# A change to a kernel

A Trainium2 kernel in raw Bass. Each change is traced through the code before it is run; then its result is given, and at the end why.

## The kernel

This version passes the check below. Parts that the changes do not touch are left out, as marked.

~~~python
from contextlib import ExitStack
import concourse.bass as bass
from concourse import mybir
F32 = mybir.dt.float32
BF16 = mybir.dt.bfloat16
U8 = mybir.dt.uint8
FP8 = mybir.dt.float8e4
I32 = mybir.dt.int32
U16 = mybir.dt.uint16
ALU = mybir.AluOpType
ACT = mybir.ActivationFunctionType
AX = mybir.AxisListType.X
P = 128
N = 6250
F = 64
E = 206250
NB = -(-N // P)
NP = NB * P
LAST = N - (NB - 1) * P
TT = -(-E // P)
TF = 1620
EP = P * TF
LAYERS = 4
NTYPES = 8
CH = 27
NCH = TF // CH
OR = 4
PB = 9
NBK = CH // PB
TC = 108
LO = 112
H1 = 7
H2 = 8
HI = H1 * H2
# ... lines 35 to 39 left out
KCOL = -(-NREC // P)
# ... lines 41 to 47 left out
EVERY = PART // 4
# ... lines 49 to 54 stand in the diff
ONE_FP8 = 56.0
TOP = 87.0
CAP = 1.0e38
# ... lines 58 to 68 left out
def gnn(nc, x_in, src, dst, etype, eweight, conv_W, conv_b, att_W, conv_nw, conv_nb, hid_W, hid_b, hid_nw, hid_nb,
        head_w, head_b, tail_w, tail_b, rel_w, W1_root, W1_rel, b1, W2_root, W2_rel, b2, out):
    with ExitStack() as ctx:
        def sb(name, shape, dt=F32):
            return ctx.enter_context(nc.sbuf_tensor(name, shape, dt))
        def sem(name):
            return ctx.enter_context(nc.semaphore(name))
        def dram(name, shape, dt=F32):
            return nc.dram_tensor(name, shape, dt, kind="Internal").ap()
        src_pad = dram("src_pad", (EP,), I32)
        dst_pad = dram("dst_pad", (EP,), I32)
        ety_pad = dram("ety_pad", (EP,), I32)
        ew_pad = dram("ew_pad", (EP,))
        digit_rows = dram("digit_rows", (3, TF, P), U8)
        onehots = dram("onehots", (NCH, P, CH * P), U8)
        heads_d = dram("heads_d", (EP, 1))
        scans_d = dram("scans_d", (EP, 1))
        rowptr_d = dram("rowptr_d", (LO * HI + 16,))
        x_d = dram("x_d", (NP, F))
        rel_d = dram("rel_d", (P, TF))
        lo_d = dram("lo_d", (EP,), U8)
        hi_d = dram("hi_d", (EP,), U8)
        d16_d = dram("d16_d", (EP,), U16)
# ... lines 92 to 95 left out
        space = sb("space", [P, 41276])
        X = sb("X", [P, NB, F])
        V = sb("V", [P, NB, F])
        arena = space[:, 0:19360]
        flats = space[:, 19360:22600].rearrange("p (a t) -> p a t", a=2)
        cont = space[:, 22600:24220]
        reset = space[:, 24220:25840]
        U = space[:, 25840:34988]
        xT = space[:, 34988:41276]
        ident = sb("ident", [P, P])
        iota_row = sb("iota_row", [P, WIN])
        iota_col = sb("iota_col", [P, 1])
        node_id = sb("node_id", [P, NB])
        ones_row = sb("ones_row", [1, P])
        starts = sb("starts", [P, NB], I32)
        ends = sb("ends", [P, NB], I32)
        heads_at = sb("heads_at", [P, HI], I32)
        table = sb("table", [P, 3, HI], BF16)
        rest = sb("rest", [P, 3, HI])
        spread = sb("spread", [P, HI])
        digit = sb("digit", [P, 1])
        is_lo = sb("is_lo", [P, 1])
        edge_of = sb("edge_of", [P, 2])
        other = sb("other", [P, 3, HI])
        gath = sb("gath", [P, NB])
        small = sb("small", [P, 6, NB])
        lastc = sb("lastc", [P, 1])
        row_a = sb("row_a", [1, P])
        row_b = sb("row_b", [1, P + 1])
        rowc = sb("rowc", [1, 4, P])
        nextc = sb("nextc", [P, 1])
        carry = sb("carry", [P, 1])
        norms = sb("norms", [P, 4, LAYERS, F])
        relw = sb("relw", [P, NTYPES])
# ... lines 130 to 136 left out
        hidT = sb("hidT", [F + 1, LAYERS, F])
        rootT = sb("rootT", [F + 1, 2, F])
        relsT = sb("relsT", [F, 2, F])
# ... lines 140 to 153 left out
        VF = V[:, :, :].rearrange("p j f -> p (j f)")
        SQ = flats[:, :, :].rearrange("p a t -> p (a t)")[:, 0:NB * F].rearrange("p (j f) -> p j f", f=F)
        peF, zF = flats[:, 0, :], flats[:, 1, :]
        junk = VF[:, 1400:1400 + TF]
        relF = reset[:, :]
        def view(at, n, dt=F32):
            v = arena[:, at:at + n]
            return v if dt == F32 else v.bitcast(dt)
        at = 0
# ... lines 163 to 169 stand in the diff
        base_f = view(at, TT)[0:1, :]; at += TT
# ... lines 171 to 177 stand in the diff
        wrow = view(12928, NRB * KC)
        w_keep = view(3456, 3 * NRB * KC // 2, BF16).rearrange("p (t k c) -> p t k c", k=3, c=HC)
        acc = arena[0:F + 1, 0:NP + WIN]
        at = NP + WIN
        A = space[:, at:at + 4 * NB * P].rearrange("p (h a s) -> p h a s", h=2, s=2 * P); at += 4 * NB * P
# ... lines 183 to 198 left out
        at = NP + WIN
# ... lines 200 to 202 left out
        rowsum = view(at, 2 * F).rearrange("p (h f) -> p h f", h=2); at += 2 * F
# ... lines 204 to 219 stand in the diff
        keyhi = share(1920, KCOL * NRB // 2, BF16).rearrange("p (k a) -> p k a", a=NRB)
        at = 1920 + KCOL * NRB // 2
# ... lines 222 to 233 left out
        psum = ctx.enter_context(nc.psum_tensor("psum", [P, 8, 512], F32))
        pb = [psum[:, i, :] for i in range(8)]
        tb = [pb[6], pb[7]]
# ... lines 237 to 239 left out
        low_ready = sem("low_ready"); low_psum = sem("low_psum"); low_copied = sem("low_copied")
        low_stored = sem("low_stored")
        rows_ready = sem("rows_ready")
        w_psum = sem("w_psum")
        bb_psum = sem("bb_psum"); bb_copied = sem("bb_copied")
        tile_row = sem("tile_row"); drows = sem("drows"); rp_ready = sem("rp_ready"); rp_psum = sem("rp_psum")
# ... lines 246 to 253 stand in the diff
        oh_loaded = [sem(f"oh_loaded{h}") for h in range(OR)]
        pick_psum = sem("pick_psum"); pick_read = sem("pick_read"); pick_mul = sem("pick_mul")
        last_ready = sem("last_ready"); row_psum = sem("row_psum"); crow_ready = sem("crow_ready")
# ... lines 257 to 262 left out
        rel_w_ready = sem("rel_w_ready"); x_back = sem("x_back"); dve_ok = sem("dve_ok")
# ... lines 264 to 266 left out
        enc_ready = sem("enc_ready"); enc_stored = sem("enc_stored"); rec_stored = sem("rec_stored")
# ... lines 268 to 280 left out
        cast_act = sem("cast_act"); cast_dve = sem("cast_dve"); applied = sem("applied"); row_ready = sem("row_ready")
# ... lines 282 to 288 stand in the diff
            n = (NB - 1) * P
            return a[0:n, :].rearrange("(j p) f -> p j f", p=P), a[n:N, :]
        @block.sync
        def _(sp):
# ... lines 293 to 311 left out
            with nc.allow_non_contiguous_dma(reason="columns of a few words"):
# ... lines 313 to 322 left out
                for i, (w, b) in enumerate([(head_w, head_b), (tail_w, tail_b)]):
# ... lines 324 to 330 stand in the diff
                sp.dma_start(base_i, dst_pad[0:TT * P].rearrange("(t e) -> t e", e=P)[:, 0:1].rearrange("t a -> a t")).then_inc(tile_row, 16)
            sp.wait_ge(keyz, 1)
            with nc.allow_non_contiguous_dma(reason="the first edge of every chunk"):
                whole_k = NREC // P
# ... lines 335 to 343 stand in the diff
                             digits8[0:TC, k, :].rearrange("t (c e) -> t c e", e=P)).then_inc(low_stored, 16)
            sp.wait_ge(low_stored, 48)
            rows_of = [digit_rows[k].rearrange("(c t) e -> c (t e)", t=CH) for k in range(3)]
            parts_of = [(0, LO), (LO, LO + H2), (LO + H2, P)]
# ... lines 348 to 386 stand in the diff
                        sp.wait_ge(pick_psum, i * OR + (k * NCH - (OR - 1 - h)))
                        sp.sem_inc(sp_ok, 1)
                        sp.dma_start(ohr[:, h, :], onehots[bass.ds(i * OR + h, 1)].rearrange("a p e -> (a p) e")).then_inc(oh_loaded[h], 16)
            def heads_in(n):
                sp.wait_ge(heads_done, ENDS_PER * (n + 1))
                sp.dma_start(zF, heads_d.rearrange("(p t) a -> p (t a)", t=TF)).then_inc(heads_loaded, 16)
            def scan_out(n, tile):
# ... lines 394 to 400 stand in the diff
                    sp.wait_ge(slot_ready, 1)
# ... lines 402 to 412 left out
                if k == 2:
# ... lines 414 to 424 stand in the diff
            scan_out(LAYERS, peF)
# ... lines 426 to 495 left out
        def _(pool):
# ... lines 497 to 504 left out
            nc.gpsimd.iota(other[:, 0, :], pattern=[[1, H1], [0, H2]], base=LO, channel_multiplier=-1,
# ... lines 506 to 511 stand in the diff
                                             in_=dst_pad.rearrange("(t e) -> t e", e=P),
# ... lines 513 to 518 stand in the diff
                                                 in_=spread[0:LO, j:j + 1], in_offset=None).then_inc(heads_done, 16)
# ... lines 520 to 548 left out
        def _(act):
            act.wait_ge(memz, 3)
            for c in range(TF // TC):
                act.wait_ge(low_psum, c + 1)
                nc.scalar.copy(srcR[:, c * P:(c + 1) * P], tb[c % 2][0:TC, 0:P]).then_inc(low_copied, 1)
# ... lines 554 to 571 stand in the diff
                    norm_parts[0] += 1
                    act.wait_ge(square_me, norm_parts[0])
                    nc.scalar.activation(SQ[:, lo:hi, :], V[:, lo:hi, :], ACT.Square, scale=DOWN ** 0.5).then_inc(squared, 1)
                    act.wait_ge(var_ready, norm_parts[0])
# ... lines 576 to 582 stand in the diff
                    act.wait_ge(rec_rows, 16 * NRB)
                    nc.scalar.copy(lo_row.rearrange("p (b e) -> p b e", e=KC), rec_lo).then_inc(lo_rows, 1)
# ... lines 585 to 662 left out
        def _(pe):
# ... lines 664 to 671 left out
            for l in range(2):
                mm = nc.tensor.transpose(pb[4][0:F, 128 + l * F:128 + (l + 1) * F], relsw[:, l, :], ident[0:F, 0:F])
# ... lines 674 to 679 left out
            pe.wait_ge(low_copied, TF // TC)
            pe.wait_ge(rows_ready, 1)
# ... lines 682 to 698 stand in the diff
                    if e or g >= 2:
                        pe.wait_ge(xt_copied, e * NXG + g - 1)
                    for j in range(4 * g, min(4 * g + 4, NB)):
                        mm = nc.tensor.transpose(tb[g % 2][0:F, (j - 4 * g) * P:(j - 4 * g + 1) * P], X[:, j, :], ident[:, :])
                    mm.then_inc(xt_psum, 1)
                pe.wait_ge(xt_copied, (e + 1) * NXG)
            def scalars(k):
                for j in range(HI):
# ... lines 707 to 733 stand in the diff
                pe.wait_ge(crow_ready, n + 1)
                nc.tensor.transpose(tb[1][:, 0:1], row_b[0:1, back:P + back], ident[0:1, 0:1]).then_inc(col_psum, 1)
            def products(n, weights, more=None):
                for g in range(NMG):
                    if g >= 6:
                        pe.wait_ge(mm_read, n * NMG + g - 5)
                    for j in range(8 * g, min(8 * g + 8, NB)):
                        o = pb[g % 6][:, (j - 8 * g) * F:(j - 8 * g + 1) * F]
                        mm = nc.tensor.matmul(o, xT[0:F + 1, j * P:(j + 1) * P], weights, start=True, stop=more is None)
# ... lines 743 to 766 left out
            def weights(n):
                for q in range(NWT):
# ... lines 769 to 774 left out
                    for j in range(4 * q, min(4 * q + 4, NDB)):
                        mm = nc.tensor.transpose(pb[q % 4][:, (j - 4 * q) * P:(j - 4 * q + 1) * P], wrow[:, j * P:(j + 1) * P], ident[:, :])
# ... lines 777 to 785 stand in the diff
# ... lines 786 to 895 left out
            def acc_rows(n):
                pe.wait_ge(summed, (n + 1) * NDB)
                M = F + 1 if n == 0 else F
# ... lines 899 to 918 left out
        def _(dve):
            count = [0]
            def link(ins):
                count[0] += 1
                ins.then_inc(link_done, 1)
                dve.wait_ge(link_done, count[0])
# ... lines 925 to 932 left out
# ... lines 933 to 958 stand in the diff
            link(nc.vector.tensor_copy(tmp.bitcast(I32), whole))
# ... lines 960 to 966 left out
            link(nc.vector.tensor_scalar(whole.bitcast(I32), tmq.bitcast(I32), 3, None, ALU.logical_shift_right))
# ... lines 968 to 973 stand in the diff
            link(nc.vector.tensor_scalar(edge_of[:, 0:1], iota_col[:, :], float(LO), None, ALU.is_ge))
# ... lines 975 to 977 left out
            link(nc.vector.tensor_scalar(edge_of[:, :], edge_of[:, :], BELOW, None, ALU.mult))
# ... lines 979 to 1042 stand in the diff
            def scale_rows(lo, hi):
# ... lines 1044 to 1069 left out
            def layernorm():
                link(nc.vector.tensor_reduce(small[:, 4, :], V[:, :, :], AX, ALU.add))
                link(nc.vector.tensor_scalar(small[:, 4, :], small[:, 4, :], 1.0 / F, None, ALU.mult))
                link(nc.vector.tensor_tensor(V[:, :, :], V[:, :, :], bc(small[:, 4, :], 0, NB), ALU.subtract))
# ... lines 1074 to 1096 stand in the diff
                    return a[:, ::-1] if back else a
# ... lines 1098 to 1146 left out
                        link(ins)
# ... lines 1148 to 1153 stand in the diff
                link(nc.vector.tensor_tensor(fold[:, :], ident[:, 0:F], ident[:, F:P], ALU.add))
# ... lines 1155 to 1177 left out
                nc.vector.tensor_tensor(slot_dst[:, :], slot_id[:, :], run[:, 3, :], ALU.subtract).then_inc(slot_ready, 1)
# ... lines 1179 to 1186 stand in the diff
                nc.vector.tensor_scalar(peF, peF, TOP, None, ALU.min).then_inc(logit_ready, 1)
# ... lines 1188 to 1192 left out
                if k == 1:
# ... lines 1194 to 1196 left out
                    link(nc.vector.tensor_tensor(hi3, rec_dst, half_dst[:, :].unsqueeze(2).to_broadcast([P, NRB, KC]), ALU.not_equal))
# ... lines 1198 to 1203 stand in the diff
                    link(nc.vector.scalar_tensor_tensor(r, n, 0.0, n, ALU.is_equal, ALU.add))
# ... lines 1205 to 1393 left out
~~~

## The check

Each version is built for the chip and then run in the instruction-level simulator with its race detector on. The run must end, and the outputs must be finite and agree with the reference within bounds. A version can fail by a data race, a semaphore race, a deadlock, NaN or inf, wrong values, a read of memory that it has not written, or a refusal by the build. The simulator fills memory that was never written with NaN and refuses most reads of bytes that still belong to an earlier tile. The race detector takes semaphore waits and drains, with what follows from them, as order. Queue order serves between TensorE's matmuls and transposes, except in the row-tile case below; on another engine it does not order a compute instruction's write after an earlier compute instruction's read, whatever the distance. It also counts as data races, when nothing orders them, two engines on one PSUM bank and 32-partition quadrant, reads included; two matmuls from different row tiles of one tiling mode into one bank and quadrant; and two Pool instructions in which different Q7 cores both read or both write the same 16 partitions, the cores being counted from each operand's start partition. A wait on an engine's compute instruction covers its earlier compute instructions. Most reads of SBUF or PSUM bytes last written under another tensor's name are refused, padding included.

## Change 1, to the kernel above

~~~diff
--- before.py
+++ after.py
@@ -49,6 +49,7 @@
 MIXED = (NB - 1) // PART * EVERY + 1
 NWT = -(-NDB // 4)
 NOROW = 100.0
+PHASES = [(1, 5), (5, 10), (10, NCH // OR)]
 CODES = 2 * -(-NDB // 8)
 HALF = (NB // 2 + 1) * P
 FMAX = 3.4028234e38
@@ -163,7 +164,6 @@
         srcFi = view(0, TF, I32)
         dstFi = view(TF, TF, I32)
         srcF = view(2 * TF, TF)
-        etyF = view(3 * TF, TF, I32)
         at = 4 * TF
         base_bc = view(at, TT); at += TT
         base_i = view(at, TT, I32)[0:1, :]; at += TT
@@ -171,7 +171,10 @@
         digits8 = view(at, 3 * (TF // TC) * P // 4, U8).rearrange("p (k x) -> p k x", k=3); at += 3 * (TF // TC) * P // 4
         assert at <= 19360
         srcR = VF[0:TC, 0:(TF // TC) * P]
-        dig = [xT[0:TC, i * (TF // TC) * P:(i + 1) * (TF // TC) * P] for i in range(3)]
+        dig = [arena[0:TC, at + i * (TF // TC) * P:at + (i + 1) * (TF // TC) * P] for i in range(3)]
+        bcast = view(at + TT, OR * CH * P // 4, U8).rearrange("p (h e) -> p h e", h=OR)
+        dstrows = view(0, NB * P, I32)
+        assert at + TT + OR * CH * P // 4 <= 19360 and at + 3 * (TF // TC) * P <= 19360
         recs = view(3456, NRB * KC)
         lo_row = view(8192, NRB * KC // 2, BF16)
         hi_row = view(10560, NRB * KC // 2, BF16)
@@ -204,16 +207,18 @@
         pieces = space[:, at:at + 3 * NB * F // 2].bitcast(BF16).rearrange("p (k x) -> p k x", k=3); at += 3 * NB * F // 2
         left = arena[:, 0:NB * F]
         assert at <= 23148
-        dstrows = xT[:, 0:NB * P].bitcast(I32)
+        etyI = view(3456, TF, I32)
+        rel_of = view(3456 + TF, TF)
+        rel_sum = view(3456 + 2 * TF, TF)
         def share(at, n, dt=F32):
             v = U[:, at:at + n]
             return v if dt == F32 else v.bitcast(dt)
-        ohb = share(0, CH * P // 2, U8).rearrange("p (h e) -> p h e", h=2)
-        bcast = share(1920, CH * P // 2, U8).rearrange("p (h e) -> p h e", h=2)
+        ohb = share(0, OR * CH * P // 4, U8).rearrange("p (h e) -> p h e", h=OR)
         ohr = view(0, OR * CH * P // 4, U8).rearrange("p (h e) -> p h e", h=OR)
         rowbox = share(3840, 3 * P).rearrange("p (h e) -> p h e", h=3)
         lo8 = share(6780, TF // 4, U8)
         padi = share(8400, P, I32)[0:16, :]
+        signs = share(4224, TT)
         hi8 = share(6780 + TF // 4, TF // 4, U8)
         d16 = share(6780 + TF // 2, TF // 2, U16)
         keylo = share(6780, KCOL * P // 2, BF16).rearrange("p (k a) -> p k a", a=P)
@@ -246,8 +251,9 @@
         rp_copied = sem("rp_copied"); rp_stored = sem("rp_stored"); rp_loaded = sem("rp_loaded")
         en_psum = sem("en_psum"); idx_ready_n = sem("idx_ready_n")
         tile_saved = sem("tile_saved")
-        bc_loaded = [sem("bc_loaded0"), sem("bc_loaded1")]
-        oh_made = sem("oh_made"); oh_saved = [sem("oh_saved0"), sem("oh_saved1")]
+        bc_loaded = [sem(f"bc_loaded{h}") for h in range(OR)]
+        oh_made = sem("oh_made"); oh_saved = [sem(f"oh_saved{h}") for h in range(OR)]
+        xt_init = sem("xt_init"); heads_found = sem("heads_found"); ety_loaded = sem("ety_loaded")
         x_ready = sem("x_ready"); xt_psum = sem("xt_psum"); xt_copied = sem("xt_copied")
         pq_psum = sem("pq_psum"); table_ready = sem("table_ready"); spread_ready = sem("spread_ready")
         heads_done = sem("heads_done"); heads_loaded = sem("heads_loaded"); heads_zero = sem("heads_zero")
@@ -282,7 +288,7 @@
         place_ready = sem("place_ready"); placed = sem("placed"); merged = sem("merged")
         NXG = -(-NB // 4)
         NMG = -(-NB // 8)
-        NLOAD = 29
+        NLOAD = 28
         ENDS_PER = 16 * HI
         block = ctx.enter_context(nc.Block())
         def node_dram(a):
@@ -324,7 +330,7 @@
                     sp.dma_start(uv[0:F, LAYERS, i:i + 1], w.unsqueeze(1)).then_inc(loaded, 16)
                     sp.dma_start(uv[F:F + 1, LAYERS, i:i + 1], b.unsqueeze(1)).then_inc(loaded, 16)
                 sp.wait_ge(padded, 16 * 10)
-                for tile, pad in ((srcFi, src_pad), (dstFi, dst_pad), (etyF, ety_pad)):
+                for tile, pad in ((srcFi, src_pad), (dstFi, dst_pad)):
                     sp.dma_start(tile, pad.rearrange("(p t) -> p t", t=TF)).then_inc(loaded, 16)
                 sp.dma_start(prevc[1:P, :], dst_pad.rearrange("(p t) -> p t", t=TF)[0:P - 1, TF - 1:TF]).then_inc(loaded, 16)
             with nc.allow_non_contiguous_dma(reason="the first edge of every tile"):
@@ -335,9 +341,6 @@
                 first_dst = dst_pad.rearrange("(c e) -> c e", e=KC)[:, 0:1]
                 sp.dma_start(keyd[:, 0:whole_k], first_dst[0:whole_k * P, :].rearrange("(k q) a -> q (k a)", q=P)).then_inc(key_loaded, 16)
                 sp.dma_start(keyd[0:NREC - whole_k * P, whole_k:KCOL], first_dst[whole_k * P:NREC, :]).then_inc(key_loaded, 16)
-            sp.wait_ge(enc_ready, 3)
-            for tile, full in ((lo8, lo_d), (hi8, hi_d), (d16, d16_d)):
-                sp.dma_start(full.rearrange("(p t) -> p t", t=TF), tile).then_inc(enc_stored, 16)
             for k in range(3):
                 sp.wait_ge(digits_ready, k + 1)
                 sp.dma_start(digit_rows[k].rearrange("(c t) e -> t c e", t=TC),
@@ -348,39 +351,33 @@
             def digits_in(h, chunk):
                 for k, (lo, hi) in enumerate(parts_of):
                     sp.dma_start(bcast[lo:hi, h, :], rows_of[k][chunk, :].rearrange("a e -> (a e)").partition_broadcast(hi - lo)).then_inc(bc_loaded[h], 16)
-            for h in range(2):
+            for h in range(OR):
                 digits_in(h, slice(h, h + 1))
-            with sp.Fori(1, NCH // 2) as i:
-                for h in range(2):
-                    sp.wait_ge(oh_made, i * 2 + (h - 1))
+            sp.wait_ge(enc_ready, 3)
+            for tile, full in ((lo8, lo_d), (hi8, hi_d), (d16, d16_d)):
+                sp.dma_start(full.rearrange("(p t) -> p t", t=TF), tile).then_inc(enc_stored, 16)
+            sp.wait_ge(next_ready, 1)
+            sp.dma_start(nextc[0:P - 1, :], cont[1:P, 0:1]).then_inc(next_loaded, 16)
+            sp.wait_ge(heads_zero, 1)
+            sp.dma_start(heads_d.rearrange("(p t) a -> p (t a)", t=TF), zF).then_inc(heads_loaded, 16)
+            with sp.Fori(1, NCH // OR) as i:
+                for h in range(OR):
+                    sp.wait_ge(oh_made, i * OR + (h + 1 - OR))
                     sp.sem_inc(sp_ok, 1)
-                    sp.dma_start(onehots[bass.ds(i * 2 + (h - 2), 1)].rearrange("a p e -> (a p) e"), ohb[:, h, :]).then_inc(oh_saved[h], 16)
-                    digits_in(h, bass.ds(i * 2 + h, 1))
-            for h in range(2):
-                sp.wait_ge(oh_made, NCH - 1 + h)
-                sp.dma_start(onehots[NCH - 2 + h], ohb[:, h, :]).then_inc(oh_saved[h], 16)
+                    sp.dma_start(onehots[bass.ds(i * OR + (h - OR), 1)].rearrange("a p e -> (a p) e"), ohb[:, h, :]).then_inc(oh_saved[h], 16)
+                    digits_in(h, bass.ds(i * OR + h, 1))
+            for h in range(OR):
+                sp.wait_ge(oh_made, NCH - OR + 1 + h)
+                sp.dma_start(onehots[NCH - OR + h], ohb[:, h, :]).then_inc(oh_saved[h], 16)
             sp.wait_ge(enc_stored, 48)
             sp.dma_start(rec_d[:, 0:KC], lo_d.rearrange("(c e) -> c e", e=KC)).then_inc(rec_stored, 16)
             sp.dma_start(rec_d[:, KC:2 * KC], hi_d.rearrange("(c e) -> c e", e=KC)).then_inc(rec_stored, 16)
             sp.dma_start(rec_d[:, 2 * KC:4 * KC].bitcast(U16), d16_d.rearrange("(c e) -> c e", e=KC)).then_inc(rec_stored, 16)
-            sp.wait_ge(next_ready, 1)
-            sp.dma_start(nextc[0:P - 1, :], cont[1:P, 0:1]).then_inc(next_loaded, 16)
-            sp.wait_ge(rp_copied, 1)
-            sp.dma_start(rowptr_d[0:NP].rearrange("(j p) -> j p", p=P), rowbox[0:NB, 0, :]).then_inc(rp_stored, 16)
-            sp.dma_start(rowptr_d[NP:NP + 1].unsqueeze(0), ones_row[0:1, 0:1]).then_inc(rp_stored, 16)
-            sp.wait_ge(rp_stored, 32)
-            sp.dma_start(rowbox[0:NB, 1, :], rowptr_d[1:NP + 1].rearrange("(j p) -> j p", p=P)).then_inc(rp_loaded, 16)
-            sp.dma_start(rowbox[0:HI, 2, 0:LO], rowptr_d[0:LO * HI].rearrange("(a p) -> a p", p=LO)).then_inc(rp_loaded, 16)
-            sp.wait_ge(rel_w_ready, 1)
-            sp.dma_start(rel_d, reset[:, :]).then_inc(tile_saved, 16)
-            sp.wait_ge(heads_zero, 1)
-            sp.dma_start(heads_d.rearrange("(p t) a -> p (t a)", t=TF), zF).then_inc(heads_loaded, 16)
             def pick_loads(k):
                 for h in range(OR):
-                    if k == 0:
-                        sp.wait_ge(oh_saved[h % 2], 16 * (NCH // 2))
-                    else:
-                        sp.wait_ge(pick_psum, k * NCH - (OR - 1 - h))
+                    if k == 1:
+                        sp.wait_ge(oh_saved[h], 16 * (NCH // OR))
+                    sp.wait_ge(pick_psum, k * NCH - (OR - 1 - h))
                     sp.dma_start(ohr[:, h, :], onehots[h]).then_inc(oh_loaded[h], 16)
                 with sp.Fori(1, NCH // OR) as i:
                     for h in range(OR):
@@ -394,7 +391,8 @@
                 sp.wait_ge(scan_ready, n + 1)
                 sp.dma_start(scans_d.rearrange("(p t) a -> p (t a)", t=TF), tile).then_inc(scan_stored, 16)
             for k in range(LAYERS):
-                pick_loads(k)
+                if k:
+                    pick_loads(k)
                 heads_in(k)
                 scan_out(k, zF)
                 if k == 0:
@@ -414,11 +412,17 @@
                     sp.wait_ge(w_kept, 1)
                     sp.dma_start(cw_d[1, :, :, 2 * P:5 * P].rearrange("d p x -> p d x"),
                                  w_keep.rearrange("p (d t) k c -> p d (t k c)", d=NDB)).then_inc(w_stored, 16)
+                    sp.wait_ge(w_stored, 16)
+                    sp.dma_start(etyI, ety_pad.rearrange("(p t) -> p t", t=TF)).then_inc(ety_loaded, 16)
+                if k == 3:
+                    sp.wait_ge(rel_w_ready, 1)
+                    sp.dma_start(rel_d, rel_sum).then_inc(tile_saved, 16)
             whole, tail = node_dram(x_in)
             sp.wait_ge(x_ready, 2 * LAYERS + 1)
             sp.dma_start(V[:, 0:NB - 1, :], whole).then_inc(x_back, 16)
             sp.dma_start(V[0:LAST, NB - 1, :], tail).then_inc(x_back, 16)
             sp.wait_ge(x_ready, 2 * LAYERS + 2)
+            sp.wait_ge(tile_saved, 16)
             sp.dma_start(relF, rel_d).then_inc(x_back, 16)
             pick_loads(LAYERS)
             heads_in(LAYERS)
@@ -506,6 +510,9 @@
                            allow_small_or_imprecise_dtypes=True).then_inc(consts, 1)
             nc.gpsimd.iota(other[:, 1, :], pattern=[[0, H1], [1, H2]], base=LO + H2, channel_multiplier=-1,
                            allow_small_or_imprecise_dtypes=True).then_inc(consts, 1)
+            nc.gpsimd.memset(xT[:, NP:], 0.0).then_inc(xt_init, 1)
+            pool.wait_ge(xt_init, 1)
+            nc.gpsimd.memset(xT[F:F + 1, :], 1.0).then_inc(xt_init, 1)
             pool.wait_ge(rp_ready, 1)
             for j in range(NB):
                 nc.gpsimd.indirect_dma_start(out=dstrows[:, j * P:(j + 1) * P], out_offset=None,
@@ -513,6 +520,7 @@
                                              in_offset=bass.IndirectOffsetOnAxis(ap=starts[:, j:j + 1], axis=0)).then_inc(drows, 16)
             def scatter_heads(n):
                 pool.wait_ge(spread_ready, n + 1)
+                pool.wait_ge(heads_found, 1)
                 pool.wait_ge(heads_loaded, 16 * (n + 1))
                 for j in range(HI):
                     nc.gpsimd.indirect_dma_start(out=heads_d, out_offset=bass.IndirectOffsetOnAxis(ap=heads_at[0:LO, j:j + 1], axis=0),
@@ -554,18 +562,25 @@
             for g in range(4):
                 act.wait_ge(bb_psum, g + 1)
                 nc.scalar.copy(base_bc[:, g * (TT // 4):(g + 1) * (TT // 4)], pb[g][:, 0:TT // 4]).then_inc(bb_copied, 1)
+            def copy_xt(e):
+                for g in range(NXG):
+                    n = min(4, NB - 4 * g) * P
+                    act.wait_ge(xt_psum, e * NXG + g + 1)
+                    nc.scalar.copy(xT[0:F, g * 512:g * 512 + n], tb[g % 2][0:F, 0:n]).then_inc(xt_copied, 1)
+            copy_xt(0)
             act.wait_ge(half_ready, 1)
             act.wait_ge(bb_copied, 4)
             for j in range(NB):
                 if j >= 1:
                     act.wait_ge(counted, j)
-                nc.scalar.activation(xT[:, 0:TT], base_bc, ACT.Sign, bias=gath[:, j:j + 1], scale=-1.0,
+                nc.scalar.activation(signs, base_bc, ACT.Sign, bias=gath[:, j:j + 1], scale=-1.0,
                                      accum_out=small[:, 0, j:j + 1]).then_inc(counted, 1)
-            def copy_xt(e):
-                for g in range(NXG):
-                    n = min(4, NB - 4 * g) * P
-                    act.wait_ge(xt_psum, e * NXG + g + 1)
-                    nc.scalar.copy(xT[0:F, g * 512:g * 512 + n], tb[g % 2][0:F, 0:n]).then_inc(xt_copied, 1)
+            act.wait_ge(rp_copied, 1)
+            nc.scalar.dma_start(rowptr_d[0:NP].rearrange("(j p) -> j p", p=P), rowbox[0:NB, 0, :]).then_inc(rp_stored, 16)
+            nc.scalar.dma_start(rowptr_d[NP:NP + 1].unsqueeze(0), ones_row[0:1, 0:1]).then_inc(rp_stored, 16)
+            act.wait_ge(rp_stored, 32)
+            nc.scalar.dma_start(rowbox[0:NB, 1, :], rowptr_d[1:NP + 1].rearrange("(j p) -> j p", p=P)).then_inc(rp_loaded, 16)
+            nc.scalar.dma_start(rowbox[0:HI, 2, 0:LO], rowptr_d[0:LO * HI].rearrange("(a p) -> a p", p=LO)).then_inc(rp_loaded, 16)
             norm_parts = [0]
             def root(parts):
                 for lo, hi in parts:
@@ -576,7 +591,8 @@
                     nc.scalar.activation(small[:, 1, lo:hi], small[:, 0, lo:hi], ACT.Sqrt, bias=epsb[:, 0:1],
                                          scale=1.0 / F).then_inc(std_ready, 1)
             for k in range(LAYERS):
-                copy_xt(2 * k)
+                if k:
+                    copy_xt(2 * k)
                 act.wait_ge(logit_ready, k + 1)
                 nc.scalar.activation(peF, peF, ACT.Exp).then_inc(exp_ready, 1)
                 if k == 1:
@@ -682,17 +698,6 @@
             for g in range(4):
                 nc.tensor.matmul(pb[g][:, 0:TT // 4], ones_row[0:1, :], base_f[:, g * (TT // 4):(g + 1) * (TT // 4)],
                                  start=True, stop=True).then_inc(bb_psum, 1)
-            pe.wait_ge(rp_ready, 2)
-            nc.tensor.transpose(tb[0][0:NB, 0:P], small[:, 2, :], ident[:, :]).then_inc(rp_psum, 1)
-            pe.wait_ge(rp_loaded, 32)
-            nc.tensor.transpose(tb[1][:, 0:NB], rowbox[0:NB, 1, :],
-                                ident[0:NB, 0:NB]).then_inc(en_psum, 1)
-            nc.tensor.transpose(tb[1][0:LO, P:P + HI], rowbox[0:HI, 2, 0:LO], ident[0:HI, 0:HI]).then_inc(en_psum, 1)
-            pe.wait_ge(last_ready, 1)
-            nc.tensor.transpose(tb[0][0:1, 0:P], lastc[:, :], ident[:, :]).then_inc(row_psum, 1)
-            pe.wait_ge(last_ready, 2)
-            nc.tensor.transpose(tb[0][0:1, 0:P], lastc[:, :], ident[:, :]).then_inc(row_psum, 1)
-            pe.wait_ge(idx_ready_n, 1)
             def transpose_x(e):
                 pe.wait_ge(x_ready, e + 1 if e < 2 * LAYERS else e + 2)
                 for g in range(NXG):
@@ -707,27 +712,51 @@
                     mm = nc.tensor.matmul(pb[0][:, 2 * j:2 * j + 2], xT[0:F + 1, j * LO:j * LO + P], uv[:, k, :],
                                           start=True, stop=True)
                 mm.then_inc(pq_psum, 1)
+            def chunk_from(rows, h):
+                for b in range(NBK):
+                    for t in range(PB):
+                        c = (b * PB + t) * P
+                        for r in range(3):
+                            mm = nc.tensor.matmul(pb[(h % 2) * NBK + b][:, t * HI:(t + 1) * HI], rows[:, h, c:c + P].bitcast(FP8),
+                                                  table[:, r, :], start=(r == 0), stop=(r == 2))
+                mm.then_inc(pick_psum, 1)
+            def first_pick():
+                pe.wait_ge(table_ready, 1)
+                for h in range(OR):
+                    pe.wait_ge(oh_made, h + 1)
+                    if h >= 2:
+                        pe.wait_ge(pick_read, h - 1)
+                    chunk_from(ohb, h)
+                for phase, (lo, hi) in enumerate(PHASES):
+                    with pe.Fori(lo, hi) as i:
+                        for h in range(OR):
+                            pe.wait_ge(oh_made, i * OR + (h + 1))
+                            pe.wait_ge(pick_read, i * OR + (h - 1))
+                            pe.sem_inc(pe_ok, 1)
+                            chunk_from(ohb, h)
+                    if phase == 1:
+                        pe.wait_ge(rp_ready, 2)
+                        nc.tensor.transpose(tb[0][0:NB, 0:P], small[:, 2, :], ident[:, :]).then_inc(rp_psum, 1)
+                        pe.wait_ge(rp_loaded, 32)
+                        nc.tensor.transpose(tb[1][:, 0:NB], rowbox[0:NB, 1, :],
+                                            ident[0:NB, 0:NB]).then_inc(en_psum, 1)
+                        nc.tensor.transpose(tb[1][0:LO, P:P + HI], rowbox[0:HI, 2, 0:LO], ident[0:HI, 0:HI]).then_inc(en_psum, 1)
+                        pe.wait_ge(last_ready, 1)
+                        nc.tensor.transpose(tb[0][0:1, 0:P], lastc[:, :], ident[:, :]).then_inc(row_psum, 1)
+                        pe.wait_ge(last_ready, 2)
+                        nc.tensor.transpose(tb[0][0:1, 0:P], lastc[:, :], ident[:, :]).then_inc(row_psum, 1)
             def pick(k):
                 pe.wait_ge(table_ready, k + 1)
-                def chunk(h):
-                    for b in range(NBK):
-                        for t in range(PB):
-                            c = (b * PB + t) * P
-                            for r in range(3):
-                                mm = nc.tensor.matmul(pb[(h % 2) * NBK + b][:, t * HI:(t + 1) * HI], ohr[:, h, c:c + P].bitcast(FP8),
-                                                      table[:, r, :], start=(r == 0), stop=(r == 2))
-                    mm.then_inc(pick_psum, 1)
                 for h in range(OR):
-                    pe.wait_ge(oh_loaded[h], 16 * (k * (NCH // OR) + 1))
-                    if k or h >= 2:
-                        pe.wait_ge(pick_read, k * NCH - 1 + h)
-                    chunk(h)
+                    pe.wait_ge(oh_loaded[h], 16 * ((k - 1) * (NCH // OR) + 1))
+                    pe.wait_ge(pick_read, k * NCH - 1 + h)
+                    chunk_from(ohr, h)
                 with pe.Fori(1, NCH // OR) as i:
                     for h in range(OR):
-                        pe.wait_ge(oh_loaded[h], i * 16 + 16 * (k * (NCH // OR) + 1))
+                        pe.wait_ge(oh_loaded[h], i * 16 + 16 * ((k - 1) * (NCH // OR) + 1))
                         pe.wait_ge(pick_read, i * OR + (k * NCH - 1 + h))
                         pe.sem_inc(pe_ok, 1)
-                        chunk(h)
+                        chunk_from(ohr, h)
             def carries(n, back=0):
                 pe.wait_ge(last_ready, n + 3)
                 nc.tensor.transpose(tb[0][0:1, 0:P], lastc[:, :], ident[:, :]).then_inc(row_psum, 1)
@@ -777,9 +806,16 @@
                     mm.then_inc(wt_psum, 1)
                 pe.wait_ge(wt_split, (n + 1) * NWT)
             for k in range(LAYERS):
+                if k == 0:
+                    pe.wait_ge(bb_copied, 4)
                 transpose_x(2 * k)
+                if k == 0:
+                    pe.wait_ge(xt_init, 2)
                 scalars(k)
-                pick(k)
+                if k == 0:
+                    first_pick()
+                else:
+                    pick(k)
                 carries(2 * k)
                 carries(2 * k + 1)
                 if k == 0:
@@ -933,26 +969,17 @@
             nc.vector.tensor_scalar(ident[:, :], iota_row[:, 0:P], iota_col[:, 0:1], None, ALU.is_equal).then_inc(identz, 2)
             dve.wait_ge(loaded, 16 * NLOAD)
             nc.vector.tensor_copy(srcF, srcFi).then_inc(low_ready, 1)
-            link(nc.vector.tensor_scalar(reset[:, :].bitcast(I32), srcFi, 127, None, ALU.bitwise_and))
-            link(nc.vector.tensor_copy(peF, reset[:, :].bitcast(I32)))
+            dve.wait_ge(tile_row, 16)
+            nc.vector.tensor_copy(base_f, base_i).then_inc(rows_ready, 1)
+            nc.vector.tensor_scalar(gath[:, :], node_id[:, :], 0.5, None, ALU.subtract).then_inc(half_ready, 1)
             link(nc.vector.tensor_copy(zF, dstFi))
-            nc.vector.tensor_copy(lo8, peF).then_inc(enc_ready, 1)
-            dve.wait_ge(enc_ready, 1)
-            dve.wait_ge(low_ready, 1)
-            link(nc.vector.tensor_scalar(srcFi, srcFi, 7, None, ALU.logical_shift_right))
-            link(nc.vector.tensor_copy(peF, srcFi))
-            nc.vector.tensor_copy(hi8, peF).then_inc(enc_ready, 1)
-            nc.vector.tensor_copy(d16, zF).then_inc(enc_ready, 1)
             link(nc.vector.tensor_copy(prevf[:, :], prevc[:, :]))
             link(nc.vector.tensor_tensor(cont[:, 1:TF], zF[:, 1:TF], zF[:, 0:TF - 1], ALU.is_equal))
             link(nc.vector.tensor_tensor(cont[:, 0:1], zF[:, 0:1], prevf[:, :], ALU.is_equal))
-            link(nc.vector.tensor_reduce(lastc[:, :], cont[:, :], AX, ALU.min))
             nc.vector.memset(nextc[:, :], 0.0).then_inc(next_ready, 1)
             dve.wait_ge(w_psum, 1)
             link(nc.vector.tensor_copy(uv[:, 0:LAYERS, :], pb[4][0:F + 1, 0:2 * LAYERS].rearrange("p (l c) -> p l c", c=2)))
-            link(nc.vector.tensor_copy(hidT[:, :, :], pb[5][0:F + 1, 0:LAYERS * F].rearrange("p (l c) -> p l c", c=F)))
-            link(nc.vector.tensor_copy(rootT[:, :, :], pb[5][0:F + 1, LAYERS * F:(LAYERS + 2) * F].rearrange("p (l c) -> p l c", c=F)))
-            link(nc.vector.tensor_copy(relsT[:, :, :], pb[4][0:F, 128:128 + 2 * F].rearrange("p (l c) -> p l c", c=F)))
+            nc.vector.memset(row_a[:, :], 0.0).then_inc(x_ready, 1)
             dve.wait_ge(low_copied, TF // TC)
             whole, tmp, tmq = dig
             link(nc.vector.tensor_scalar(whole, srcR, 0.25, 1.0 / LO, ALU.add, ALU.mult))
@@ -968,6 +995,20 @@
             nc.vector.tensor_copy(digits8[0:TC, 1, :], whole.bitcast(I32)).then_inc(digits_ready, 1)
             link(nc.vector.tensor_scalar(tmq.bitcast(I32), tmq.bitcast(I32), H2 - 1, None, ALU.bitwise_and))
             nc.vector.tensor_copy(digits8[0:TC, 2, :], tmq.bitcast(I32)).then_inc(digits_ready, 1)
+            nc.vector.tensor_copy(d16, zF).then_inc(enc_ready, 1)
+            link(nc.vector.tensor_scalar(reset[:, :].bitcast(I32), srcFi, 127, None, ALU.bitwise_and))
+            link(nc.vector.tensor_copy(peF, reset[:, :].bitcast(I32)))
+            nc.vector.tensor_copy(lo8, peF).then_inc(enc_ready, 1)
+            dve.wait_ge(enc_ready, 2)
+            nc.vector.memset(zF, 0.0).then_inc(heads_zero, 1)
+            dve.wait_ge(low_ready, 1)
+            link(nc.vector.tensor_scalar(srcFi, srcFi, 7, None, ALU.logical_shift_right))
+            link(nc.vector.tensor_copy(peF, srcFi))
+            nc.vector.tensor_copy(hi8, peF).then_inc(enc_ready, 1)
+            link(nc.vector.tensor_scalar(reset[:, :], cont[:, :], CAP, None, ALU.mult))
+            link(nc.vector.tensor_copy(hidT[:, :, :], pb[5][0:F + 1, 0:LAYERS * F].rearrange("p (l c) -> p l c", c=F)))
+            link(nc.vector.tensor_copy(rootT[:, :, :], pb[5][0:F + 1, LAYERS * F:(LAYERS + 2) * F].rearrange("p (l c) -> p l c", c=F)))
+            link(nc.vector.tensor_copy(relsT[:, :, :], pb[4][0:F, 128:128 + 2 * F].rearrange("p (l c) -> p l c", c=F)))
             dve.wait_ge(consts, 6)
             link(nc.vector.tensor_scalar(is_lo[:, :], iota_col[:, :], float(LO), None, ALU.is_lt))
             link(nc.vector.tensor_scalar(edge_of[:, 1:2], iota_col[:, :], float(LO + H2), None, ALU.is_ge))
@@ -979,64 +1020,78 @@
             for r in range(2):
                 link(nc.vector.tensor_scalar(other[:, r, :], other[:, r, :], 0.0, edge_of[:, r:r + 1], ALU.not_equal, ALU.mult))
             link(nc.vector.tensor_tensor(other[:, 2, :], other[:, 0, :], other[:, 1, :], ALU.add))
-            dve.wait_ge(tile_row, 16)
-            nc.vector.tensor_copy(base_f, base_i).then_inc(rows_ready, 1)
-            nc.vector.tensor_scalar(gath[:, :], node_id[:, :], 0.5, None, ALU.subtract).then_inc(half_ready, 1)
+            def table_of(k):
+                dve.wait_ge(pq_psum, k + 1)
+                pqs = pb[0][:, 0:2 * HI].rearrange("p (j c) -> p j c", c=2)
+                nc.vector.tensor_copy(spread[:, :], pqs[:, :, 1]).then_inc(spread_ready, 1)
+                link(nc.vector.scalar_tensor_tensor(rest[:, 2, :], pqs[:, :, 0], is_lo[:, 0:1], other[:, 2, :], ALU.mult, ALU.add))
+                link(nc.vector.tensor_copy(table[:, 0, :], rest[:, 2, :]))
+                link(nc.vector.tensor_tensor(rest[:, 0, :], rest[:, 2, :], table[:, 0, :], ALU.subtract))
+                link(nc.vector.tensor_copy(table[:, 1, :], rest[:, 0, :]))
+                link(nc.vector.tensor_tensor(rest[:, 1, :], rest[:, 0, :], table[:, 1, :], ALU.subtract))
+                nc.vector.tensor_copy(table[:, 2, :], rest[:, 1, :]).then_inc(table_ready, 1)
+            def pick_of(at, h):
+                banks = psum[:, h * NBK:(h + 1) * NBK, 0:PB * HI].rearrange("p b (t a) -> p b t a", a=HI)
+                nc.vector.tensor_reduce(peF[:, at].rearrange("p (b t) -> p b t", t=PB), banks, AX, ALU.max).then_inc(pick_read, 1)
             def columns(h):
                 nc.vector.tensor_scalar(ohb[:, h, :], bcast[:, h, :], digit[:, 0:1], ONE_FP8, ALU.is_equal,
                                         ALU.mult).then_inc(oh_made, 1)
-            for h in range(2):
-                dve.wait_ge(bc_loaded[h], 48)
-                columns(h)
-            with dve.Fori(1, NCH // 2) as i:
-                for h in range(2):
-                    dve.wait_ge(bc_loaded[h], i * 48 + 48)
-                    dve.wait_ge(oh_saved[h], i * 16)
+            def first_rows():
+                dve.wait_ge(counted, NB)
+                link(nc.vector.tensor_scalar(small[:, 1, :], small[:, 0, :], 0.5, TT / 2.0 - 1.0, ALU.mult, ALU.add))
+                link(nc.vector.tensor_scalar(small[:, 1, :], small[:, 1, :], 0.0, None, ALU.max))
+                dve.wait_ge(padded, 160)
+                nc.vector.tensor_copy(starts[:, :], small[:, 1, :]).then_inc(rp_ready, 1)
+            def row_bounds():
+                dve.wait_ge(drows, 16 * NB)
+                for j in range(NB):
+                    link(nc.vector.tensor_scalar(junk[:, 0:P], dstrows[:, j * P:(j + 1) * P], node_id[:, j:j + 1], None, ALU.is_lt,
+                                                 ALU.add, accum_out=small[:, 0, j:j + 1]))
+                link(nc.vector.scalar_tensor_tensor(small[:, 2, :], small[:, 1, :], float(P), small[:, 0, :], ALU.mult, ALU.add))
+                link(nc.vector.tensor_scalar(small[:, 3, :], node_id[:, :], float(-N), 0.0, ALU.add, ALU.max))
+                link(nc.vector.tensor_tensor(small[:, 2, :], small[:, 2, :], small[:, 3, :], ALU.add))
+                nc.vector.memset(row_b[:, 0:1], 0.0).then_inc(rp_ready, 1)
+                link(nc.vector.tensor_reduce(lastc[:, :], cont[:, :], AX, ALU.min))
+                dve.wait_ge(rp_psum, 1)
+                nc.vector.tensor_copy(rowbox[0:NB, 0, :], tb[0][0:NB, 0:P]).then_inc(rp_copied, 1)
+                dve.wait_ge(en_psum, 2)
+                nc.vector.tensor_copy(heads_at[0:LO, :], tb[1][0:LO, P:P + HI]).then_inc(heads_found, 1)
+                link(nc.vector.tensor_scalar(small[:, 4, :], tb[1][:, 0:NB], -1.0, None, ALU.add))
+                link(nc.vector.tensor_copy(ends[:, :], small[:, 4, :]))
+                nc.vector.memset(row_b[:, :], 0.0).then_inc(last_ready, 1)
+                dve.wait_ge(row_psum, 1)
+                link(nc.vector.tensor_copy(rowc[:, 0, :], tb[0][0:1, 0:P]))
+                link(nc.vector.tensor_scalar(rowc[:, 1, :], rowc[:, 0, :], CAP, None, ALU.mult))
+                link(nc.vector.tensor_scalar(rowc[:, 2, :], rowc[:, 0, :], 1.0, CAP, ALU.subtract, ALU.mult))
+                dve.wait_ge(next_loaded, 16)
+                link(nc.vector.tensor_reduce(lastc[:, :], cont[:, 1:TF], AX, ALU.min))
+                nc.vector.tensor_tensor(lastc[:, :], lastc[:, :], nextc[:, :], ALU.min).then_inc(last_ready, 1)
+                dve.wait_ge(row_psum, 2)
+                link(nc.vector.tensor_scalar(rowc[:, 3, :], tb[0][0:1, 0:P], 1.0, CAP, ALU.subtract, ALU.mult))
+            def first_pick():
+                for h in range(OR):
+                    dve.wait_ge(bc_loaded[h], 48)
                     columns(h)
-            dve.wait_ge(counted, NB)
-            link(nc.vector.tensor_scalar(small[:, 1, :], small[:, 0, :], 0.5, TT / 2.0 - 1.0, ALU.mult, ALU.add))
-            link(nc.vector.tensor_scalar(small[:, 1, :], small[:, 1, :], 0.0, None, ALU.max))
-            dve.wait_ge(padded, 160)
-            nc.vector.tensor_copy(starts[:, :], small[:, 1, :]).then_inc(rp_ready, 1)
-            dve.wait_ge(drows, 16 * NB)
-            for j in range(NB):
-                link(nc.vector.tensor_scalar(junk[:, 0:P], dstrows[:, j * P:(j + 1) * P], node_id[:, j:j + 1], None, ALU.is_lt,
-                                             ALU.add, accum_out=small[:, 0, j:j + 1]))
-            link(nc.vector.scalar_tensor_tensor(small[:, 2, :], small[:, 1, :], float(P), small[:, 0, :], ALU.mult, ALU.add))
-            link(nc.vector.tensor_scalar(small[:, 3, :], node_id[:, :], float(-N), 0.0, ALU.add, ALU.max))
-            link(nc.vector.tensor_tensor(small[:, 2, :], small[:, 2, :], small[:, 3, :], ALU.add))
-            nc.vector.memset(row_b[:, 0:1], 0.0).then_inc(rp_ready, 1)
-            dve.wait_ge(rp_psum, 1)
-            nc.vector.tensor_copy(rowbox[0:NB, 0, :], tb[0][0:NB, 0:P]).then_inc(rp_copied, 1)
-            dve.wait_ge(en_psum, 2)
-            link(nc.vector.tensor_copy(heads_at[0:LO, :], tb[1][0:LO, P:P + HI]))
-            link(nc.vector.tensor_scalar(small[:, 4, :], tb[1][:, 0:NB], -1.0, None, ALU.add))
-            link(nc.vector.tensor_copy(ends[:, :], small[:, 4, :]))
-            nc.vector.memset(row_b[:, :], 0.0).then_inc(last_ready, 1)
-            dve.wait_ge(row_psum, 1)
-            link(nc.vector.tensor_copy(rowc[:, 0, :], tb[0][0:1, 0:P]))
-            link(nc.vector.tensor_scalar(rowc[:, 1, :], rowc[:, 0, :], CAP, None, ALU.mult))
-            link(nc.vector.tensor_scalar(rowc[:, 2, :], rowc[:, 0, :], 1.0, CAP, ALU.subtract, ALU.mult))
-            dve.wait_ge(next_loaded, 16)
-            link(nc.vector.tensor_reduce(lastc[:, :], cont[:, 1:TF], AX, ALU.min))
-            nc.vector.tensor_tensor(lastc[:, :], lastc[:, :], nextc[:, :], ALU.min).then_inc(last_ready, 1)
-            dve.wait_ge(row_psum, 2)
-            link(nc.vector.tensor_scalar(rowc[:, 3, :], tb[0][0:1, 0:P], 1.0, CAP, ALU.subtract, ALU.mult))
-            nc.vector.memset(zF, 0.0).then_inc(heads_zero, 1)
-            for e in range(NTYPES):
-                link(nc.vector.tensor_scalar(reset[:, :] if e == 0 else junk, etyF, float(e), relw[:, e:e + 1],
-                                             ALU.is_equal, ALU.mult))
-                if e:
-                    link(nc.vector.tensor_tensor(reset[:, :], reset[:, :], junk, ALU.add))
-            nc.vector.memset(row_b[:, :], 0.0).then_inc(rel_w_ready, 1)
-            dve.wait_ge(drows, 16 * NB)
-            nc.vector.memset(lastc[:, :], 0.0).then_inc(idx_ready_n, 1)
-            dve.wait_ge(oh_made, NCH)
-            link(nc.vector.memset(xT[:, NP:], 0.0))
-            link(nc.vector.memset(xT[F:F + 1, :], 1.0))
-            dve.wait_ge(tile_saved, 16)
-            link(nc.vector.tensor_scalar(reset[:, :], cont[:, :], CAP, None, ALU.mult))
-            nc.vector.memset(row_a[:, :], 0.0).then_inc(x_ready, 1)
+                    if h == 0:
+                        table_of(0)
+                    else:
+                        dve.wait_ge(pick_psum, h)
+                        pick_of(slice((h - 1) * CH, h * CH), (h - 1) % 2)
+                for phase, (lo, hi) in enumerate(PHASES):
+                    with dve.Fori(lo, hi) as i:
+                        for h in range(OR):
+                            dve.wait_ge(bc_loaded[h], i * 48 + 48)
+                            dve.wait_ge(oh_saved[h], i * 16)
+                            columns(h)
+                            dve.wait_ge(pick_psum, i * OR + h)
+                            pick_of(bass.ds(i * (OR * CH) + (h - 1) * CH, CH), (h - 1) % 2)
+                    if phase == 0:
+                        first_rows()
+                    if phase == 1:
+                        row_bounds()
+                dve.wait_ge(pick_psum, NCH)
+                pick_of(slice((NCH - 1) * CH, NCH * CH), (NCH - 1) % 2)
+                dve.wait_ge(pick_read, NCH)
             def bc(v, lo, hi):
                 return v[:, lo:hi].unsqueeze(2).to_broadcast([P, hi - lo, F])
             norm_parts = [0]
@@ -1074,23 +1129,12 @@
                 scale_rows(0, NB)
                 nc.vector.tensor_tensor(X[:, :, :], V[:, :, :], bc(small[:, 3, :], 0, NB), ALU.mult).then_inc(x_ready, 1)
             def pick(k):
-                dve.wait_ge(pq_psum, k + 1)
-                pqs = pb[0][:, 0:2 * HI].rearrange("p (j c) -> p j c", c=2)
-                nc.vector.tensor_copy(spread[:, :], pqs[:, :, 1]).then_inc(spread_ready, 1)
-                link(nc.vector.scalar_tensor_tensor(rest[:, 2, :], pqs[:, :, 0], is_lo[:, 0:1], other[:, 2, :], ALU.mult, ALU.add))
-                link(nc.vector.tensor_copy(table[:, 0, :], rest[:, 2, :]))
-                link(nc.vector.tensor_tensor(rest[:, 0, :], rest[:, 2, :], table[:, 0, :], ALU.subtract))
-                link(nc.vector.tensor_copy(table[:, 1, :], rest[:, 0, :]))
-                link(nc.vector.tensor_tensor(rest[:, 1, :], rest[:, 0, :], table[:, 1, :], ALU.subtract))
-                nc.vector.tensor_copy(table[:, 2, :], rest[:, 1, :]).then_inc(table_ready, 1)
+                table_of(k)
                 base = k * NCH
                 with dve.Fori(0, NCH // 2) as i:
                     for h in range(2):
-                        t = i * (2 * CH) + h * CH
                         dve.wait_ge(pick_psum, i * 2 + (base + h + 1))
-                        banks = psum[:, h * NBK:(h + 1) * NBK, 0:PB * HI].rearrange("p b (t a) -> p b t a", a=HI)
-                        nc.vector.tensor_reduce(peF[:, bass.ds(t, CH)].rearrange("p (b t) -> p b t", t=PB), banks, AX,
-                                                ALU.max).then_inc(pick_read, 1)
+                        pick_of(bass.ds(i * (2 * CH) + h * CH, CH), h)
                 dve.wait_ge(pick_read, base + NCH)
             def scan(n, tile, data, factors, row, op0, op1, first, back=0):
                 def way(a):
@@ -1148,6 +1192,8 @@
             def slots():
                 dve.wait_ge(key_loaded, 32)
                 dve.wait_ge(enc_stored, 48)
+                for h in range(OR):
+                    dve.wait_ge(oh_saved[h], 16 * (NCH // OR))
                 dve.wait_ge(consts, 4)
                 link(nc.vector.tensor_copy(iota_bf[:, :], iota_row[:, :]))
                 link(nc.vector.tensor_copy(ident_bf[:, :], ident[:, :]))
@@ -1179,8 +1225,18 @@
                 dve.wait_ge(slot_psum, 1)
                 link(nc.vector.tensor_tensor(slot_rel[:, :], slot_dst[:, :], pb[5][:, 384:384 + NRB], ALU.subtract))
                 link(nc.vector.tensor_copy(slot_base[:, :], slot_dst[0:1, :]))
+            def relations():
+                dve.wait_ge(ety_loaded, 16)
+                for e in range(NTYPES):
+                    link(nc.vector.tensor_scalar(rel_sum if e == 0 else rel_of, etyI, float(e), relw[:, e:e + 1], ALU.is_equal, ALU.mult))
+                    if 0 < e < NTYPES - 1:
+                        link(nc.vector.tensor_tensor(rel_sum, rel_sum, rel_of, ALU.add))
+                nc.vector.tensor_tensor(rel_sum, rel_sum, rel_of, ALU.add).then_inc(rel_w_ready, 1)
             for k in range(LAYERS):
-                pick(k)
+                if k == 0:
+                    first_pick()
+                else:
+                    pick(k)
                 spread_heads(2 * k, k)
                 link(nc.vector.tensor_tensor(peF, peF, zF, ALU.add))
                 link(nc.vector.scalar_tensor_tensor(peF, peF, 0.2, peF, ALU.mult, ALU.max))
@@ -1198,6 +1254,8 @@
                     nc.vector.scalar_tensor_tensor(hi3, hi3, NOROW, rec_hi, ALU.mult, ALU.add).then_inc(hi_rows, 1)
                 if k == 2:
                     weights(0)
+                if k == 3:
+                    relations()
                 for g, (lo, hi) in enumerate(PARTS):
                     dve.wait_ge(ends_gathered[g], 16 * (hi - lo) * (k + 1))
                     n, r, x, v = gath[:, lo:hi], small[:, 5, lo:hi], X[:, lo:hi, :], V[:, lo:hi, :]
~~~

### Trace

1. Hunks in order.
 - `PHASES` splits 1..15.
 - `etyF` goes. `dig` and `dstrows` move from xT to arena, and `bcast` moves from U to arena.
 - `etyI`, `rel_of` and `rel_sum` are new arena views. `ohb` grows to OR=4 slots, and `signs` is new in U.
 - `bc_loaded` and `oh_saved` become four each. `xt_init`, `heads_found` and `ety_loaded` are new. NLOAD goes from 29 to 28.
 - SP: one load is removed, encoder stores move, the one-hot loop runs four slots, the rowptr DMAs leave, pick_loads starts at k=1, and ety load and rel store move to k=2 and k=3.
 - Pool: xT memsets and a `heads_found` wait.
 - ACT: `copy_xt(0)` comes before the Sign loop and ACT issues the rowptr DMAs.
 - PE: `first_pick` reads `ohb` directly, with the row transposes after phase 1.
 - DVE: reordered preparation, `table_of`, `pick_of`, `first_rows`, `row_bounds`, `first_pick`, `relations`, and oh_saved waits in `slots`.

2. Arena layout. TF=1620 gives `at`=6480, and TT=1612. base_bc ends at 8092, base_i at 9704, base_f at 11316, and digits8 (1440) at 12756. `dig` is 12756..18516 and `bcast` is 14368..17824, so they overlap. Can a broadcast land on live digits? SP issues `digits_in` after digits_ready 3 and low_stored 48. The third increment sits on the last read of `tmq`, and the wait covers earlier DVE work, so it cannot.

3. `dstrows` is words 0..6272, over srcFi, dstFi and srcF. Pool gathers after rp_ready 1, emitted by `first_rows` after phase 0. The DVE reads of srcFi and dstFi are earlier and covered. PE's reads of srcF precede low_copied, which DVE waited for. Base_bc starts at 6480, clear of it.

4. U layout. `ohb` is 0..3456, `rowbox` 3840..4224, `signs` 4224..5836, lo8/hi8/d16 6780..8400, `padi` from 8400. These are disjoint. `keyhi` at 1920 overlaps `ohb`; `slots` follows `pick_psum` NCH and now waits `oh_saved[h]` at 240, so both the PE reads and the stores are over. Any left-out view in U at 222-233 cannot be checked.

5. One-hot ring. Chunk c=4i+h. DVE waits bc_loaded 48i+48 and oh_saved 16i, writes slot h, then waits pick_psum c and reduces chunk c-1. PE waits oh_made c+1 and pick_read c-1. SP waits oh_made c-3, stores chunk c-4 and refills bcast.
 - First trip, i=1, h=0: SP waits 1 and stores onehots[0]; DVE waits 96 and 16, then pick_psum 4, and writes peF[81:108] from bank half 1.
 - Middle, c=20: PE waits oh_made 21, pick_read 19.
 - Last, c=59: SP waits 56; the tail stores wait 57..60; DVE then waits pick_psum 60 and reduces chunk 59.

 Does DVE overwrite a slot PE still reads? Before columns(c) it has waited pick_psum c-1, past chunk c-4. Does a PSUM half collide? PE writes c after chunk c-2 was read, while DVE reads the other three banks. Each semaphore has one chunk's DMAs in flight, so the three-DMA total of 48 is unambiguous.

6. Start of the ring. SP waits enc_ready 3, next_ready and heads_zero before its loop. DVE emits all three before `first_pick`, and the first four broadcasts are already issued. No cycle. enc_ready now counts d16, lo8, hi8: the wait for 2 precedes both the zF memset and the reuse of peF. The linked `reset` multiply after hi8 covers hi8's read before `pick_of` writes peF.

7. Table and PSUM. PE reaches scalars(0) after bb_copied 4, x_ready 1 and xt_init 2. `uv` is linked before x_ready. PE writes 112 columns of pb[0]; DVE copies `spread` and builds `table`, and PE chunk 0 waits table_ready 1, which covers the pb[0] reads and the hidT/relsT reads of pb[4] and pb[5].

8. xT. Pool writes columns 6272..6288 and row 64, the second memset after xt_init 1. ACT writes rows 0..63, columns below 6272, so the writes are disjoint. The last scalar slice ends at 55*112+128=6288, inside what was written.

9. Row pointers. Could ACT, PE and DVE block each other? After phase 1, DVE has made chunk 39 and PE has multiplied it. DVE needs drows; Pool needs rp_ready 1 from phase 0; `counted` needs ACT, whose xT copies precede first_pick. Then rp_ready 2, rp_psum, rp_copied, ACT's stores (32), loads (32), en_psum 2, last_ready 1, row_psum 1, last_ready 2, row_psum 2 follow in line. Only tb[0] and tb[1] are used, and each rewrite follows DVE's read. `heads_at` reaches Pool through heads_found.

10. The Trainium skill states that a DMA's data has landed only once the full count of 16 has arrived. ACT waits rp_stored 32 for two stores, so its reloads are safe from stale DRAM.

11. Layers k≥1. `ohr` (0..3456) is loaded after pick_psum 57 and more, which lies beyond PE's rp_ready 2, hence after the `dstrows` reads. At k=1 SP waits oh_saved[h] 240; onehots[4i+h] uses the same slot. PE's oh_loaded base of (k-1)*15 matches, as no loads occur for k=0. Trip i=1,h=0,k=1 of SP waits pick_psum 61, the slot's first use.

12. Relations. etyI is 3456..5076, rel_of to 6696, rel_sum to 8316. All lie in w_keep's old range, which SP has stored; it waits w_stored 16. Whether another left-out DMA shares w_stored is not printed. e=0 fills rel_sum, e=1..6 are added in the loop, e=7 in the closing add. SP stores it at k=3 and waits tile_saved 16 before reading rel_d back. `reset` now holds CAP·cont from the start, and relF replaces it only after x_ready 2·LAYERS+2.

13. Removed waits. `idx_ready_n` loses its printed increment and its printed PE wait together; no other printed line waits on it. One removed load of 16 matches NLOAD 28.

14. Weighing. No printed line yields a failure. The riskiest new access is PE reading `ohb` while DVE refills the four-slot ring; `dve.wait_ge(pick_psum, i * OR + h)` of the step before closes it. Left-out views and semaphores leave some doubt. The forecast is a pass.

Verdict before the run: it passes the check (chance of passing: 77 in 100).

### Result

The version passed the check. It also gave the right result on a Trainium2 chip.

## Why change 1 passed

A near version failed with a data race:

~~~text
RaceCondition: Single-core race (core 0)
WRITE(space) without proper synchronization with prior op READ(space) which is DVE instruction #29, but this WRITE is only synchronized with DVE instructions through #18.
Prior Instruction I-84924 : DVE TensorCopy wait:S[link_done]>=15 out=[dt.uint8@space_set+47184:[[165104, 108], [1, 1920]]] in=[dt.int32@space_set+12756:[[41276, 108], [1, 1920]]]  update:S[digits_ready]++1
[cut]
~~~

From that version to this one:

~~~diff
--- before.py
+++ after.py
@@ -173,5 +173,4 @@
         srcR = VF[0:TC, 0:(TF // TC) * P]
         dig = [arena[0:TC, at + i * (TF // TC) * P:at + (i + 1) * (TF // TC) * P] for i in range(3)]
-        signs = view(at, TT)
         bcast = view(at + TT, OR * CH * P // 4, U8).rearrange("p (h e) -> p h e", h=OR)
         dstrows = view(0, NB * P, I32)
@@ -220,4 +219,5 @@
         lo8 = share(6780, TF // 4, U8)
         padi = share(8400, P, I32)[0:16, :]
+        signs = share(4224, TT)
         hi8 = share(6780 + TF // 4, TF // 4, U8)
         d16 = share(6780 + TF // 2, TF // 2, U16)
~~~

The place that could most easily have broken is ACT's scratch for the `ACT.Sign` loop. In the old kernel `half_ready` came after the digit code, so a wait on it covered the reads of `dig`, which lay in xT as the Sign output did. Now DVE increments `half_ready` before the digits. The latest signal ACT has from DVE, `x_ready` through `copy_xt(0)`, also precedes them. Nothing orders the Sign loop after the digit reads.

Only the place saves it: `signs = share(4224, TT)` is U words 4224 to 5836, clear of `ohb` (to 3456), `rowbox` (3840 to 4224) and `lo8` (from 6780). `dig` is in the arena.

The near version had `signs = view(at, TT)`, arena words 12756 to 14368, inside `dig[0]` (12756 to 14676). Its message names the DVE read at 12756 with `S[digits_ready]++1`. The output at byte 47184 is word 11796, the k=1 part of `digits8`, so this is the copy of `whole`. The write is synchronized only through DVE #18, the read is #29. The message does not name the writer; likely it is ACT's first Sign activation. The rule, from the check and the message: a write after another engine's read needs an ordering wait.

The trace in hindsight. The disjointness sum in step 4, with `signs` at 4224..5836, is what decides it. The trace did not ask what orders the Sign loop after the digit reads, so it reached the placement without its reason, and step 14 ranked the `ohb` ring as riskiest instead. Step 4's "`slots` follows `pick_psum` NCH" rests on a call that is not printed, and step 12's w_keep range rests on sizes not printed. The pass settles both doubts for the checker; the correct chip run is separate evidence.

To carry over. When a signal such as `half_ready` is moved earlier on its engine, list which reads its wait used to cover, and check that every scratch the waiting engine writes lies clear of those bytes or is ordered after those reads by another wait.
